# Non-local block: start-up load order and engine order, the order of the Vector step, and the placement of TensorE's softmax wait

A Trainium2 kernel in raw Bass, reviewed for correctness before it was run.

## The reference

~~~python
import numpy as np
import jax
import jax.numpy as jnp
def _softmax(x, axis=-1):
    return jax.nn.softmax(x, axis=axis)
def _gelu(x):
    return jax.nn.gelu(x, approximate=True)
def _silu(x):
    return jax.nn.silu(x)
def _sigmoid(x):
    return jax.nn.sigmoid(x)
def _layernorm(x, axis=-1, eps=1e-5):
    m = jnp.mean(x, axis=axis, keepdims=True)
    v = jnp.var(x, axis=axis, keepdims=True)
    return (x - m) / jnp.sqrt(v + eps)
def _scatter_add(tgt, idx, src, axis=0):
    return tgt.at[idx].add(src)
def _segment_sum(src, seg, n):
    return jax.ops.segment_sum(src, seg, n)
kernel_name = 'mk_conv_seq_d1_conv_nchw1024_6e6e71'
def setup_inputs(seed: int = 0):
    np.random.seed(seed)
    _w = jnp.asarray
    def _rec_inputs():
        import jax
        import jax.numpy as jnp
        _gk = jax.random.key(seed)
        x = -0.000125 + 0.9999 * jax.random.normal(jax.random.fold_in(_gk, 1), (32, 1024, 32, 32), jnp.float32)
        return x
    x = _rec_inputs()
    def _L0_conv_setup():
        import jax, jax.numpy as jnp
        import numpy as np
        HPLANES = 256
        def _maxpool2(x):
            B, C, H, W = x.shape
            return x.reshape(B, C, H // 2, 2, W // 2, 2).max(axis=(3, 5))
        key = jax.random.key(seed)
        ks = jax.random.split(key, 5)
        B, C, H, W = (32, 1024, 32, 32)
        hp = HPLANES
        std = 0.01
        return {'x': jax.random.normal(ks[0], (B, C, H, W), jnp.float32), 'theta_w': jax.random.normal(ks[1], (hp, C), jnp.float32) * std, 'theta_b': jnp.zeros((hp,), jnp.float32), 'phi_w': jax.random.normal(ks[2], (hp, C), jnp.float32) * std, 'phi_b': jnp.zeros((hp,), jnp.float32), 'g_w': jax.random.normal(ks[3], (hp, C), jnp.float32) * std, 'g_b': jnp.zeros((hp,), jnp.float32), 'z_w': jax.random.normal(ks[4], (C, hp), jnp.float32) * std, 'z_b': jnp.zeros((C,), jnp.float32)}
    _L0_conv_all = _L0_conv_setup()
    _L0_conv_in = {k: v for k, v in _L0_conv_all.items() if k in ('theta_w', 'theta_b', 'phi_w', 'phi_b', 'g_w', 'g_b', 'z_w', 'z_b', )}
    del _L0_conv_all
    return {
        "x": x,
        "L0_conv_theta_w": _L0_conv_in["theta_w"],
        "L0_conv_theta_b": _L0_conv_in["theta_b"],
        "L0_conv_phi_w": _L0_conv_in["phi_w"],
        "L0_conv_phi_b": _L0_conv_in["phi_b"],
        "L0_conv_g_w": _L0_conv_in["g_w"],
        "L0_conv_g_b": _L0_conv_in["g_b"],
        "L0_conv_z_w": _L0_conv_in["z_w"],
        "L0_conv_z_b": _L0_conv_in["z_b"],
    }
def reference(x, L0_conv_theta_w, L0_conv_theta_b, L0_conv_phi_w, L0_conv_phi_b, L0_conv_g_w, L0_conv_g_b, L0_conv_z_w, L0_conv_z_b):
    import jax
    import jax.numpy as jnp
    def _L0_conv_ref(x, theta_w, theta_b, phi_w, phi_b, g_w, g_b, z_w, z_b):
        import jax, jax.numpy as jnp
        import numpy as np
        HPLANES = 256
        def _maxpool2(x):
            B, C, H, W = x.shape
            return x.reshape(B, C, H // 2, 2, W // 2, 2).max(axis=(3, 5))
        B, C, H, W = x.shape
        hp = theta_w.shape[0]
        q = jnp.einsum('bchw,dc->bdhw', x, theta_w) + theta_b[None, :, None, None]
        q = q.reshape(B, hp, H * W)
        xpool = _maxpool2(x)
        k = jnp.einsum('bchw,dc->bdhw', xpool, phi_w) + phi_b[None, :, None, None]
        k = k.reshape(B, hp, -1)
        v = jnp.einsum('bchw,dc->bdhw', xpool, g_w) + g_b[None, :, None, None]
        v = v.reshape(B, hp, -1)
        qk = jnp.einsum('bdn,bdm->bnm', q, k) * hp ** (-0.5)
        p = jax.nn.softmax(qk, axis=-1)
        vp = jnp.einsum('bdm,bnm->bdn', v, p)
        vp = vp.reshape(B, hp, H, W)
        out = jnp.einsum('bdhw,cd->bchw', vp, z_w) + z_b[None, :, None, None]
        return out + x
    def _gn(v, G=32, eps=1e-5):
        B_, C_, H_, W_ = v.shape
        g = v.reshape(B_, G, C_ // G, H_, W_)
        m = jnp.mean(g, axis=(2, 3, 4), keepdims=True)
        s = jnp.var(g, axis=(2, 3, 4), keepdims=True)
        return ((g - m) / jnp.sqrt(s + eps)).reshape(v.shape)
    def _ln_c(v, eps=1e-6):
        m = jnp.mean(v, axis=1, keepdims=True)
        s = jnp.var(v, axis=1, keepdims=True)
        return (v - m) / jnp.sqrt(s + eps)
    def _ln_t(v, eps=1e-5):
        m = jnp.mean(v, axis=-1, keepdims=True)
        s = jnp.var(v, axis=-1, keepdims=True)
        return (v - m) / jnp.sqrt(s + eps)
    def _to_tokens(v):
        B_, C_, H_, W_ = v.shape
        return v.reshape(B_, C_, H_ * W_).transpose(0, 2, 1)
    def _from_tokens(t, like):
        B_, C_, H_, W_ = like.shape
        return t.transpose(0, 2, 1).reshape(B_, C_, H_, W_)
    x = _L0_conv_ref(x, L0_conv_theta_w, L0_conv_theta_b, L0_conv_phi_w, L0_conv_phi_b, L0_conv_g_w, L0_conv_g_b, L0_conv_z_w, L0_conv_z_b)
    return x
_drawn_inputs = setup_inputs
def setup_inputs(seed=0):
    import zlib
    import numpy as np
    out = dict(_drawn_inputs(seed))
    spreads = {'L0_conv_theta_b': (0.0, 0.8),
     'L0_conv_phi_b': (0.0, 0.8),
     'L0_conv_g_b': (0.0, 0.467),
     'L0_conv_z_b': (0.0, 0.1)}
    factors = {'L0_conv_theta_w': 8.0, 'L0_conv_phi_w': 8.0}
    for name, (base, spread) in spreads.items():
        noise = np.random.default_rng([zlib.crc32(name.encode()), seed]).standard_normal(out[name].shape)
        drawn = base * np.exp(spread * noise) if base else spread * noise
        out[name] = jnp.asarray(drawn.astype(out[name].dtype))
    for name, factor in factors.items():
        out[name] = (out[name] * factor).astype(out[name].dtype)
    return out
~~~

## The kernel before

This version passed the check below.

~~~python
import concourse.bass as bass
from concourse import mybir
from contextlib import ExitStack
P = 128
Q = 32
IMAGES = 32
C = 1024
D = 256
SIDE = 32
N = SIDE * SIDE
M = N // 4
KT = C // P
DT = D // P
MT = M // P
H = N // 2
MH = M // 2
NT = H // P
HALVES = 2 * IMAGES
BUFS = 4
TURNS = (HALVES - 1) // BUFS
CH = 4
KC = KT // CH
SCALE = float(D) ** -0.5
STORES = 4
OS = KT // STORES
PIECES = 4
WP = KT * D // PIECES
THETA, PHI, G, Z = range(4)
TH_B, PH_B, G_B, Z_B = 0, DT, 2 * DT, 3 * DT
NB = 3 * DT + KT
HI, LO = 0, 1
PRODUCTS = ((HI, HI), (HI, LO), (LO, HI))
def non_local_block(nc, x, theta_wt, phi_wt, g_wt, z_wt, biases, out):
    f32 = mybir.dt.float32
    f32r = mybir.dt.float32r
    ALU = mybir.AluOpType
    ACT = mybir.ActivationFunctionType
    AX = mybir.AxisListType
    x_v = x.rearrange("(u i) (k p) (j n) -> i j u p k n", i=BUFS // 2, p=P, j=2)
    out_v = out.rearrange("b (k p) (j n) -> b j p k n", p=P, j=2)
    weights_dram = [w.rearrange("(c k p) d -> c p k d", c=PIECES, p=P) for w in (theta_wt, phi_wt, g_wt)]
    z_dram = z_wt.rearrange("(t p) (c n) -> t c p n", p=P, n=WP)
    with ExitStack() as ctx:
        def sb(name, shape, dt):
            return ctx.enter_context(nc.sbuf_tensor(name, shape, dt))
        def sem(name):
            return ctx.enter_context(nc.semaphore(name))
        theta = [sb(f"theta_{s}", [P, KT, D], f32r) for s in ("hi", "lo")]
        phi = [sb(f"phi_{s}", [P, KT, D], f32r) for s in ("hi", "lo")]
        gw = [sb(f"g_{s}", [P, KT, D], f32r) for s in ("hi", "lo")]
        zw = [sb(f"z_{s}", [P, DT, C], f32r) for s in ("hi", "lo")]
        weights = [theta, phi, gw, zw]
        bias = sb("bias", [P, NB], f32)
        phi_bias = sb("phi_bias", [P, DT], f32)
        xb = [sb(f"x{i}", [P, KT, H], f32) for i in range(BUFS)]
        xs = [sb(f"x_split_{s}", [P, KT, H], f32r) for s in ("hi", "lo")]
        rowmax = sb("rowmax", [P, KC * H // 2], f32)
        pooled = sb("pooled", [P, KT, MH], f32)
        xp = [sb(f"xp_{s}", [P, KT, M], f32r) for s in ("hi", "lo")]
        q = [sb(f"q_{s}", [P, DT, H], f32r) for s in ("hi", "lo")]
        k = [sb(f"k_{s}", [P, DT, M], f32r) for s in ("hi", "lo")]
        vt = [sb(f"vt_{s}", [P, MT, D], f32r) for s in ("hi", "lo")]
        probs = sb("probs", [P, NT, M], f32)
        negmax = sb("negmax", [P, NT], f32)
        rowsum = sb("rowsum", [P, NT], f32)
        rowinv = sb("rowinv", [P, NT], f32)
        pt_raw = sb("pt_raw", [P, MT, H], f32)
        pt = [sb(f"pt_{s}", [P, MT, H], f32r) for s in ("hi", "lo")]
        att = [sb(f"att_{s}", [P, DT, H], f32r) for s in ("hi", "lo")]
        bank = [ctx.enter_context(nc.psum_tensor(f"bank{i}", [P, 512], f32)) for i in range(8)]
        q_bank = bank[0:2]
        s_bank = bank[2:4]
        a_bank = bank[4:6]
        o_bank = [bank[6], bank[7], bank[2], bank[3]]
        k_bank, v_bank = bank[6], bank[7]
        w_loaded = [[sem(f"w_loaded{i}{p}") for p in range(PIECES)] for i in range(len(weights))]
        bias_loaded = sem("bias_loaded")
        x_loaded = [[sem(f"x_loaded{i}{c}") for c in range(CH)] for i in range(BUFS)]
        stored = sem("stored")
        w_hi = sem("w_hi")
        w_ready = sem("w_ready")
        phi_bias_ready = sem("phi_bias_ready")
        x_hi = sem("x_hi")
        x_ready = sem("x_ready")
        x_used = sem("x_used")
        rowmax_done = sem("rowmax_done")
        pooled_done = sem("pooled_done")
        xp_hi = sem("xp_hi")
        xp_ready = sem("xp_ready")
        q_done = sem("q_done")
        q_hi = sem("q_hi")
        q_ready = sem("q_ready")
        k_done = sem("k_done")
        k_hi = sem("k_hi")
        k_ready = sem("k_ready")
        v_done = sem("v_done")
        v_hi = sem("v_hi")
        v_ready = sem("v_ready")
        s_done = sem("s_done")
        max_ready = sem("max_ready")
        exp_done = sem("exp_done")
        inv_done = sem("inv_done")
        p_ready = sem("p_ready")
        pt_raw_done = sem("pt_raw_done")
        pt_hi = sem("pt_hi")
        pt_ready = sem("pt_ready")
        a_done = sem("a_done")
        att_hi = sem("att_hi")
        att_ready = sem("att_ready")
        o_done = sem("o_done")
        o_ready = sem("o_ready")
        def raw(t):
            return t.bitcast(f32)
        def flat(t):
            return t[:, :, :].rearrange("p a b -> p (a b)")
        def piece(i, p, part):
            return flat(weights[i][part])[:, p * WP:(p + 1) * WP]
        def staged(i, p):
            at = (i % 2 * PIECES + p) * WP
            return flat(xb[2 + i // 2])[:, at:at + WP]
        def load_weights(eng, i):
            for p in range(PIECES):
                if i == Z:
                    src, dst = z_dram[p // (PIECES // DT), p % (PIECES // DT)], staged(i, p)
                else:
                    src, dst = weights_dram[i][p], staged(i, p).rearrange("p (k d) -> p k d", d=D)
                eng.dma_start(dst, src).then_inc(w_loaded[i][p], 16)
        def steps(eng, step):
            step(0, 0)
            with eng.Fori(0, TURNS) as turn:
                for s in range(1, BUFS + 1):
                    step(turn, s)
            for s in range(1, BUFS):
                step(TURNS, s)
        def is_first(turn, s):
            return s == 0
        def exists(turn, s, ahead):
            return not isinstance(turn, int) or BUFS * turn + s + ahead < HALVES
        def upto(turn, s, each, more):
            return turn * (BUFS * each) + (s * each + more)
        def image_of(turn, s, more=0):
            return turn * (BUFS // 2) + (s // 2 + more)
        block = ctx.enter_context(nc.Block())
        @block.sync
        def _(sp):
            def load(buf, turn):
                for c in range(CH):
                    ks = slice(c * KC, (c + 1) * KC)
                    sp.dma_start(xb[buf][:, ks, :], x_v[buf // 2, buf % 2, turn, :, ks, :]).then_inc(x_loaded[buf][c], 16)
            load(0, 0)
            load(1, 0)
            for i in (PHI, G, Z):
                load_weights(sp, i)
            sp.wait_ge(w_ready, (PHI + 1) * PIECES)
            load(2, 0)
            sp.wait_ge(w_ready, (Z + 1) * PIECES)
            load(3, 0)
            def store(turn, s):
                for g in range(STORES):
                    sp.wait_ge(o_ready, upto(turn, s, KT, (g + 1) * OS))
                    ks = slice(g * OS, (g + 1) * OS)
                    sp.dma_start(out_v[image_of(turn, s), s % 2, :, ks, :], xb[s % BUFS][:, ks, :]).then_inc(stored, 16)
                if exists(turn, s, BUFS):
                    sp.wait_ge(stored, upto(turn, s, 16 * STORES, 16 * STORES))
                    load(s % BUFS, turn + 1)
            def step(turn, s):
                if not is_first(turn, s):
                    store(turn, s - 1)
            steps(sp, step)
            store(TURNS, BUFS - 1)
            sp.wait_ge(stored, HALVES * STORES * 16)
        @block.scalar
        def _(act):
            load_weights(act, THETA)
            act.dma_start(bias[:, :], biases).then_inc(bias_loaded, 16)
            def hi_weights(i, p):
                act.wait_ge(w_loaded[i][p], 16)
                nc.scalar.activation(piece(i, p, HI), staged(i, p), ACT.Copy,
                                     scale=SCALE if i == PHI else 1.0).then_inc(w_hi, 1)
            def hi_x(turn, s, c):
                ks = slice(c * KC, (c + 1) * KC)
                act.wait_ge(x_loaded[s % BUFS][c], turn * 16 + 16 * (s // BUFS + 1))
                nc.scalar.activation(xs[HI][:, ks, :], xb[s % BUFS][:, ks, :], ACT.Copy).then_inc(x_hi, 1)
            def hi_pooled(turn, s):
                act.wait_ge(pooled_done, upto(turn, s, CH, CH))
                nc.scalar.activation(xp[HI][:, :, (s % 2) * MH:(s % 2 + 1) * MH], pooled[:, :, :], ACT.Copy).then_inc(xp_hi, 1)
            def hi_q(turn, s):
                for m in range(DT):
                    if m < DT - 1:
                        act.wait_ge(q_done, upto(turn, s, DT - 1, m + 1))
                    else:
                        act.wait_ge(x_used, upto(turn, s, CH, CH))
                    nc.scalar.activation(q[HI][:, m, :], q_bank[m][:, :], ACT.Identity,
                                         bias=bias[:, TH_B + m:TH_B + m + 1]).then_inc(q_hi, 1)
            def hi_k(image):
                act.wait_ge(k_done, image + 1)
                for m in range(DT):
                    nc.scalar.activation(k[HI][:, m, :], k_bank[:, m * M:(m + 1) * M], ACT.Identity,
                                         bias=phi_bias[:, m:m + 1]).then_inc(k_hi, 1)
            def hi_att(turn, s):
                for m in range(DT):
                    act.wait_ge(a_done, upto(turn, s, DT, m + 1))
                    nc.scalar.activation(att[HI][:, m, :], a_bank[m][:, :], ACT.Identity,
                                         bias=bias[:, G_B + m:G_B + m + 1]).then_inc(att_hi, 1)
            for c in range(CH):
                hi_weights(THETA, c)
                hi_x(0, 0, c)
            hi_pooled(0, 0)
            hi_pooled(0, 1)
            for p in range(PIECES):
                hi_weights(PHI, p)
            act.wait_ge(bias_loaded, 16)
            hi_q(0, 0)
            for p in range(PIECES):
                hi_weights(G, p)
            for c in range(CH):
                act.wait_ge(x_used, c + 1)
                hi_x(0, 1, c)
            for p in range(PIECES):
                hi_weights(Z, p)
            act.wait_ge(phi_bias_ready, 1)
            hi_k(0)
            def step(turn, s):
                def hi_x_ahead(c):
                    if exists(turn, s, 2):
                        act.wait_ge(x_used, upto(turn, s + 1, CH, c + 1))
                        hi_x(turn, s + 2, c)
                if not is_first(turn, s):
                    hi_att(turn, s - 1)
                if s % 2 == 0:
                    act.wait_ge(v_done, image_of(turn, s, 1))
                    nc.scalar.activation(flat(vt[HI]), v_bank[:, :], ACT.Copy).then_inc(v_hi, 1)
                for i in range(NT):
                    if i % 2 == 0:
                        act.wait_ge(max_ready, upto(turn, s, 2, i // 2 + 1))
                    nc.scalar.activation(probs[:, i, :], s_bank[i // 2][:, (i % 2) * M:(i % 2 + 1) * M], ACT.Exp,
                                         bias=negmax[:, i:i + 1], accum_out=rowsum[:, i:i + 1]).then_inc(exp_done, 1)
                act.wait_ge(inv_done, upto(turn, s, 1, 1))
                for i in range(NT):
                    nc.scalar.activation(probs[:, i, :], probs[:, i, :], ACT.Copy, scale=rowinv[:, i:i + 1]).then_inc(p_ready, 1)
                for c in (0, 1, 2):
                    hi_x_ahead(c)
                if exists(turn, s, 1):
                    hi_q(turn, s + 1)
                act.wait_ge(pt_raw_done, upto(turn, s, P // Q, P // Q))
                nc.scalar.activation(flat(pt[HI]), flat(pt_raw), ACT.Copy).then_inc(pt_hi, 1)
                if exists(turn, s, 2):
                    if s % 2 == 0:
                        act.wait_ge(v_done, image_of(turn, s, 1))
                    hi_pooled(turn, s + 2)
                hi_x_ahead(3)
                if s % 2 and exists(turn, s, 1):
                    hi_k(image_of(turn, s, 1))
            steps(act, step)
            hi_att(TURNS, BUFS - 1)
        @block.gpsimd
        def _(pool):
            def lo_x(turn, s, c):
                ks = slice(c * KC, (c + 1) * KC)
                pool.wait_ge(x_hi, upto(turn, s, CH, c + 1))
                nc.gpsimd.tensor_tensor(xs[LO][:, ks, :], xb[s % BUFS][:, ks, :], raw(xs[HI][:, ks, :]),
                                        ALU.subtract).then_inc(x_ready, 1)
            for h in range(2):
                for c in range(CH):
                    lo_x(0, h, c)
            def step(turn, s):
                ahead = exists(turn, s, 2)
                for c in (0, 1, 2) if ahead else ():
                    lo_x(turn, s + 2, c)
                pool.wait_ge(pt_hi, upto(turn, s, 1, 1))
                nc.gpsimd.tensor_tensor(flat(pt[LO]), flat(pt_raw), raw(flat(pt[HI])), ALU.subtract).then_inc(pt_ready, 1)
                if ahead:
                    ms = slice((s % 2) * MH, (s % 2 + 1) * MH)
                    pool.wait_ge(xp_hi, upto(turn, s + 2, 1, 1))
                    nc.gpsimd.tensor_tensor(xp[LO][:, :, ms], pooled[:, :, :], raw(xp[HI][:, :, ms]),
                                            ALU.subtract).then_inc(xp_ready, 1)
                    lo_x(turn, s + 2, 3)
            steps(pool, step)
        @block.vector
        def _(dve):
            def lo_weights(i, p):
                dve.wait_ge(w_hi, i * PIECES + p + 1)
                nc.vector.scalar_tensor_tensor(out=piece(i, p, LO), in0=staged(i, p),
                                               scalar=SCALE if i == PHI else 1.0, in1=raw(piece(i, p, HI)),
                                               op0=ALU.mult, op1=ALU.subtract).then_inc(w_ready, 1)
            def max_pool(turn, s, c):
                ks = slice(c * KC, (c + 1) * KC)
                dve.wait_ge(x_loaded[s % BUFS][c], turn * 16 + 16 * (s // BUFS + 1))
                if not (is_first(turn, s) and c == 0):
                    dve.wait_ge(pooled_done, upto(turn, s, CH, c))
                rows = xb[s % BUFS][:, ks, :].rearrange("p k (r two w) -> p (k r) two w", two=2, w=SIDE)
                nc.vector.tensor_tensor(rowmax[:, :].rearrange("p (r w) -> p r w", w=SIDE), rows[:, :, 0, :],
                                        rows[:, :, 1, :], ALU.max).then_inc(rowmax_done, 1)
                dve.wait_ge(rowmax_done, upto(turn, s, CH, c + 1))
                cols = rowmax[:, :].rearrange("p (w two) -> p w two", two=2)
                nc.vector.tensor_tensor(flat(pooled)[:, c * KC * MH:(c + 1) * KC * MH], cols[:, :, 0], cols[:, :, 1],
                                        ALU.max).then_inc(pooled_done, 1)
            def lo_q(turn, s):
                for m in range(DT):
                    dve.wait_ge(q_hi, upto(turn, s, DT, m + 1))
                    nc.vector.scalar_tensor_tensor(out=q[LO][:, m, :], in0=q_bank[m][:, :],
                                                   scalar=bias[:, TH_B + m:TH_B + m + 1], in1=raw(q[HI][:, m, :]),
                                                   op0=ALU.add, op1=ALU.subtract).then_inc(q_ready, 1)
            def lo_k(image):
                dve.wait_ge(k_hi, image * DT + DT)
                for m in range(DT):
                    nc.vector.scalar_tensor_tensor(out=k[LO][:, m, :], in0=k_bank[:, m * M:(m + 1) * M],
                                                   scalar=phi_bias[:, m:m + 1], in1=raw(k[HI][:, m, :]),
                                                   op0=ALU.add, op1=ALU.subtract).then_inc(k_ready, 1)
            def lo_att(turn, s):
                for m in range(DT):
                    dve.wait_ge(att_hi, upto(turn, s, DT, m + 1))
                    nc.vector.scalar_tensor_tensor(out=att[LO][:, m, :], in0=a_bank[m][:, :],
                                                   scalar=bias[:, G_B + m:G_B + m + 1], in1=raw(att[HI][:, m, :]),
                                                   op0=ALU.add, op1=ALU.subtract).then_inc(att_ready, 1)
            def transpose_probs():
                for b in range(P // Q):
                    for a in range(P // Q):
                        src = probs[a * Q:(a + 1) * Q, :, :].rearrange("p i (t b m) -> p i t b m", t=MT, m=Q)[:, :, :, b, :]
                        dst = pt_raw[b * Q:(b + 1) * Q, :, :].rearrange("p t (i a n) -> p i t a n", i=NT, n=Q)[:, :, :, a, :]
                        last = nc.vector.transpose(dst, src)
                    last.then_inc(pt_raw_done, 1)
            def finish(turn, s):
                for i in range(KT):
                    dve.wait_ge(o_done, upto(turn, s, KT, i + 1))
                    tile = xb[s % BUFS][:, i, :]
                    nc.vector.scalar_tensor_tensor(out=tile, in0=o_bank[i % 4][:, :], scalar=bias[:, Z_B + i:Z_B + i + 1],
                                                   in1=tile, op0=ALU.add, op1=ALU.add).then_inc(o_ready, 1)
            for c in range(CH):
                lo_weights(THETA, c)
                max_pool(0, 0, c)
            for h in range(2):
                if h == 1:
                    for c in range(CH):
                        max_pool(0, 1, c)
                ms = slice(h * MH, (h + 1) * MH)
                dve.wait_ge(xp_hi, h + 1)
                nc.vector.tensor_tensor(xp[LO][:, :, ms], pooled[:, :, :], raw(xp[HI][:, :, ms]),
                                        ALU.subtract).then_inc(xp_ready, 1)
            for p in range(PIECES):
                lo_weights(PHI, p)
            dve.wait_ge(bias_loaded, 16)
            nc.vector.tensor_scalar(phi_bias[:, :], bias[:, PH_B:PH_B + DT], SCALE, None,
                                    ALU.mult).then_inc(phi_bias_ready, 1)
            lo_q(0, 0)
            for i in (G, Z):
                for p in range(PIECES):
                    lo_weights(i, p)
            dve.wait_ge(phi_bias_ready, 1)
            lo_k(0)
            def step(turn, s):
                def pool_ahead(c):
                    if exists(turn, s, 2):
                        max_pool(turn, s + 2, c)
                if not is_first(turn, s):
                    lo_att(turn, s - 1)
                if s % 2 == 0:
                    dve.wait_ge(v_hi, image_of(turn, s, 1))
                    nc.vector.tensor_tensor(flat(vt[LO]), v_bank[:, :], raw(flat(vt[HI])), ALU.subtract).then_inc(v_ready, 1)
                for b in range(2):
                    dve.wait_ge(s_done, upto(turn, s, 2, b + 1))
                    nc.vector.tensor_reduce(negmax[:, 2 * b:2 * b + 2], s_bank[b][:, :].rearrange("p (i m) -> p i m", m=M),
                                            AX.X, ALU.max, negate=True).then_inc(max_ready, 1)
                if exists(turn, s, 2):
                    dve.wait_ge(xp_ready, upto(turn, s + 1, 1, 1))
                pool_ahead(0)
                dve.wait_ge(exp_done, upto(turn, s, NT, NT))
                nc.vector.reciprocal(rowinv[:, :], rowsum[:, :]).then_inc(inv_done, 1)
                pool_ahead(1)
                dve.wait_ge(p_ready, upto(turn, s, NT, NT))
                transpose_probs()
                pool_ahead(2)
                pool_ahead(3)
                if exists(turn, s, 1):
                    lo_q(turn, s + 1)
                if not is_first(turn, s):
                    finish(turn, s - 1)
                if s % 2 and exists(turn, s, 1):
                    lo_k(image_of(turn, s, 1))
            steps(dve, step)
            lo_att(TURNS, BUFS - 1)
            finish(TURNS, BUFS - 1)
        @block.tensor
        def _(pe):
            def product(dst, stationary, moving, start, stop):
                for n, (a, b) in enumerate(PRODUCTS):
                    last = nc.tensor.matmul(dst, stationary(a), moving(b), start=start and n == 0,
                                            stop=stop and n == len(PRODUCTS) - 1)
                return last
            def project_q(turn, s, c):
                pe.wait_ge(x_ready, upto(turn, s, CH, c + 1))
                for m in range(DT):
                    for kt in range(c * KC, (c + 1) * KC):
                        last = product(q_bank[m][:, :], lambda a: theta[a][:, kt, m * P:(m + 1) * P],
                                       lambda b: xs[b][:, kt, :], kt == 0, kt == KT - 1)
                    if c == CH - 1 and m < DT - 1:
                        last.then_inc(q_done, 1)
                last.then_inc(x_used, 1)
            def project_k():
                for m in range(DT):
                    for kt in range(KT):
                        last = product(k_bank[:, m * M:(m + 1) * M], lambda a: phi[a][:, kt, m * P:(m + 1) * P],
                                       lambda b: xp[b][:, kt, :], kt == 0, kt == KT - 1)
                last.then_inc(k_done, 1)
            def project_v():
                for m in range(MT):
                    for kt in range(KT):
                        last = product(v_bank[:, m * D:(m + 1) * D], lambda a: xp[a][:, kt, m * P:(m + 1) * P],
                                       lambda b: gw[b][:, kt, :], kt == 0, kt == KT - 1)
                last.then_inc(v_done, 1)
            def project_out(turn, s):
                pe.wait_ge(att_ready, upto(turn, s, DT, DT))
                for i in range(KT):
                    if i >= 4:
                        pe.wait_ge(o_ready, upto(turn, s, KT, i - 3))
                    for m in range(DT):
                        last = product(o_bank[i % 4][:, :], lambda a: zw[a][:, m, i * P:(i + 1) * P],
                                       lambda b: att[b][:, m, :], m == 0, m == DT - 1)
                    last.then_inc(o_done, 1)
            for c in range(CH):
                pe.wait_ge(w_ready, THETA * PIECES + c + 1)
                project_q(0, 0, c)
            pe.wait_ge(w_ready, (PHI + 1) * PIECES)
            pe.wait_ge(xp_ready, 2)
            project_k()
            pe.wait_ge(w_ready, (G + 1) * PIECES)
            project_v()
            pe.wait_ge(w_ready, (Z + 1) * PIECES)
            def step(turn, s):
                pe.wait_ge(k_ready, image_of(turn, s, 1) * DT)
                pe.wait_ge(q_ready, upto(turn, s, DT, DT))
                for i in range(NT):
                    for m in range(DT):
                        last = product(s_bank[i // 2][:, (i % 2) * M:(i % 2 + 1) * M],
                                       lambda a: q[a][:, m, i * P:(i + 1) * P], lambda b: k[b][:, m, :],
                                       m == 0, m == DT - 1)
                    if i % 2:
                        last.then_inc(s_done, 1)
                if exists(turn, s, 1):
                    for c in range(CH):
                        project_q(turn, s + 1, c)
                pe.wait_ge(v_ready, image_of(turn, s, 1))
                pe.wait_ge(exp_done, upto(turn, s, NT, NT))
                if not is_first(turn, s):
                    project_out(turn, s - 1)
                ahead = s % 2 and exists(turn, s, 1)
                if ahead:
                    pe.wait_ge(xp_ready, upto(turn, s + 2, 1, 1))
                    pe.wait_ge(o_ready, upto(turn, s - 1, KT, 5))
                    project_k()
                pe.wait_ge(pt_ready, upto(turn, s, 1, 1))
                for m in range(DT):
                    for mt in range(MT):
                        last = product(a_bank[m][:, :], lambda a: vt[a][:, mt, m * P:(m + 1) * P],
                                       lambda b: pt[b][:, mt, :], mt == 0, mt == MT - 1)
                    last.then_inc(a_done, 1)
                if ahead:
                    pe.wait_ge(o_ready, upto(turn, s - 1, KT, 6))
                    project_v()
                if not is_first(turn, s):
                    pe.wait_ge(o_ready, upto(turn, s - 1, KT, KT))
            steps(pe, step)
            project_out(TURNS, BUFS - 1)
def kernel(x, L0_conv_theta_w, L0_conv_theta_b, L0_conv_phi_w, L0_conv_phi_b, L0_conv_g_w, L0_conv_g_b,
           L0_conv_z_w, L0_conv_z_b):
    import numpy as np
    import concourse.bacc as bacc
    from concourse.bass_utils import run_bass_kernel_spmd
    def columns(b):
        return np.asarray(b).reshape(-1, P).T
    x = np.asarray(x)
    arrays = {
        "x": np.ascontiguousarray(x.reshape(IMAGES, C, N)),
        "theta_wt": np.ascontiguousarray(np.asarray(L0_conv_theta_w).T),
        "phi_wt": np.ascontiguousarray(np.asarray(L0_conv_phi_w).T),
        "g_wt": np.ascontiguousarray(np.asarray(L0_conv_g_w).T),
        "z_wt": np.ascontiguousarray(np.asarray(L0_conv_z_w).T),
        "biases": np.ascontiguousarray(np.concatenate(
            [columns(L0_conv_theta_b), columns(L0_conv_phi_b), columns(L0_conv_g_b), columns(L0_conv_z_b)], axis=1)),
    }
    nc = bacc.Bacc("TRN2", target_bir_lowering=False, num_devices=1, dynamic_dma_scratch_size=1024)
    f32 = mybir.dt.float32
    args = [nc.dram_tensor(name, a.shape, f32, kind="ExternalInput").ap() for name, a in arrays.items()]
    out = nc.dram_tensor("out", (IMAGES, C, N), f32, kind="ExternalOutput").ap()
    non_local_block(nc, *args, out)
    result = run_bass_kernel_spmd(nc, [arrays], core_ids=[0])
    return result.results[0]["out"].reshape(x.shape)
~~~

## The change

The change shortens start-up by putting the theta pieces on the SP queue, interleaved with the first x chunks that are consumed beside them, and by moving the phi split earlier on ScalarE and VectorE. In each step VectorE takes the softmax reciprocal before it pools ahead. It also splits the next q before the last pooling chunk, so ScalarE and TensorE are released sooner. TensorE begins the output projection while the softmax still reads the score banks, and waits for the exponentials only before the first output tile that reuses a score bank.

~~~diff
--- before.py
+++ after.py
@@ -117,10 +117,10 @@
             return flat(weights[i][part])[:, p * WP:(p + 1) * WP]
         def staged(i, p):
             at = (i % 2 * PIECES + p) * WP
             return flat(xb[2 + i // 2])[:, at:at + WP]
-        def load_weights(eng, i):
-            for p in range(PIECES):
+        def load_weights(eng, i, ps=range(PIECES)):
+            for p in ps:
                 if i == Z:
                     src, dst = z_dram[p // (PIECES // DT), p % (PIECES // DT)], staged(i, p)
                 else:
                     src, dst = weights_dram[i][p], staged(i, p).rearrange("p (k d) -> p k d", d=D)
@@ -142,13 +142,15 @@
             return turn * (BUFS // 2) + (s // 2 + more)
         block = ctx.enter_context(nc.Block())
         @block.sync
         def _(sp):
-            def load(buf, turn):
-                for c in range(CH):
+            def load(buf, turn, cs=range(CH)):
+                for c in cs:
                     ks = slice(c * KC, (c + 1) * KC)
                     sp.dma_start(xb[buf][:, ks, :], x_v[buf // 2, buf % 2, turn, :, ks, :]).then_inc(x_loaded[buf][c], 16)
-            load(0, 0)
+            for c in range(CH):
+                load_weights(sp, THETA, (c,))
+                load(0, 0, (c,))
             load(1, 0)
             for i in (PHI, G, Z):
                 load_weights(sp, i)
             sp.wait_ge(w_ready, (PHI + 1) * PIECES)
@@ -170,9 +172,8 @@
             store(TURNS, BUFS - 1)
             sp.wait_ge(stored, HALVES * STORES * 16)
         @block.scalar
         def _(act):
-            load_weights(act, THETA)
             act.dma_start(bias[:, :], biases).then_inc(bias_loaded, 16)
             def hi_weights(i, p):
                 act.wait_ge(w_loaded[i][p], 16)
                 nc.scalar.activation(piece(i, p, HI), staged(i, p), ACT.Copy,
@@ -205,11 +206,11 @@
             for c in range(CH):
                 hi_weights(THETA, c)
                 hi_x(0, 0, c)
             hi_pooled(0, 0)
-            hi_pooled(0, 1)
             for p in range(PIECES):
                 hi_weights(PHI, p)
+            hi_pooled(0, 1)
             act.wait_ge(bias_loaded, 16)
             hi_q(0, 0)
             for p in range(PIECES):
                 hi_weights(G, p)
@@ -332,14 +333,14 @@
             for h in range(2):
                 if h == 1:
                     for c in range(CH):
                         max_pool(0, 1, c)
+                    for p in range(PIECES):
+                        lo_weights(PHI, p)
                 ms = slice(h * MH, (h + 1) * MH)
                 dve.wait_ge(xp_hi, h + 1)
                 nc.vector.tensor_tensor(xp[LO][:, :, ms], pooled[:, :, :], raw(xp[HI][:, :, ms]),
                                         ALU.subtract).then_inc(xp_ready, 1)
-            for p in range(PIECES):
-                lo_weights(PHI, p)
             dve.wait_ge(bias_loaded, 16)
             nc.vector.tensor_scalar(phi_bias[:, :], bias[:, PH_B:PH_B + DT], SCALE, None,
                                     ALU.mult).then_inc(phi_bias_ready, 1)
             lo_q(0, 0)
@@ -360,20 +361,20 @@
                 for b in range(2):
                     dve.wait_ge(s_done, upto(turn, s, 2, b + 1))
                     nc.vector.tensor_reduce(negmax[:, 2 * b:2 * b + 2], s_bank[b][:, :].rearrange("p (i m) -> p i m", m=M),
                                             AX.X, ALU.max, negate=True).then_inc(max_ready, 1)
+                dve.wait_ge(exp_done, upto(turn, s, NT, NT))
+                nc.vector.reciprocal(rowinv[:, :], rowsum[:, :]).then_inc(inv_done, 1)
                 if exists(turn, s, 2):
                     dve.wait_ge(xp_ready, upto(turn, s + 1, 1, 1))
                 pool_ahead(0)
-                dve.wait_ge(exp_done, upto(turn, s, NT, NT))
-                nc.vector.reciprocal(rowinv[:, :], rowsum[:, :]).then_inc(inv_done, 1)
                 pool_ahead(1)
                 dve.wait_ge(p_ready, upto(turn, s, NT, NT))
                 transpose_probs()
                 pool_ahead(2)
-                pool_ahead(3)
                 if exists(turn, s, 1):
                     lo_q(turn, s + 1)
+                pool_ahead(3)
                 if not is_first(turn, s):
                     finish(turn, s - 1)
                 if s % 2 and exists(turn, s, 1):
                     lo_k(image_of(turn, s, 1))
@@ -407,11 +408,13 @@
                     for kt in range(KT):
                         last = product(v_bank[:, m * D:(m + 1) * D], lambda a: xp[a][:, kt, m * P:(m + 1) * P],
                                        lambda b: gw[b][:, kt, :], kt == 0, kt == KT - 1)
                 last.then_inc(v_done, 1)
-            def project_out(turn, s):
+            def project_out(turn, s, scores_waited):
                 pe.wait_ge(att_ready, upto(turn, s, DT, DT))
                 for i in range(KT):
+                    if i == 2 and not scores_waited:
+                        pe.wait_ge(exp_done, upto(turn, s + 1, NT, NT))
                     if i >= 4:
                         pe.wait_ge(o_ready, upto(turn, s, KT, i - 3))
                     for m in range(DT):
                         last = product(o_bank[i % 4][:, :], lambda a: zw[a][:, m, i * P:(i + 1) * P],
@@ -439,11 +442,10 @@
                 if exists(turn, s, 1):
                     for c in range(CH):
                         project_q(turn, s + 1, c)
                 pe.wait_ge(v_ready, image_of(turn, s, 1))
-                pe.wait_ge(exp_done, upto(turn, s, NT, NT))
-                if not is_first(turn, s):
-                    project_out(turn, s - 1)
+                if not is_first(turn, s):
+                    project_out(turn, s - 1, False)
                 ahead = s % 2 and exists(turn, s, 1)
                 if ahead:
                     pe.wait_ge(xp_ready, upto(turn, s + 2, 1, 1))
                     pe.wait_ge(o_ready, upto(turn, s - 1, KT, 5))
@@ -459,9 +461,9 @@
                     project_v()
                 if not is_first(turn, s):
                     pe.wait_ge(o_ready, upto(turn, s - 1, KT, KT))
             steps(pe, step)
-            project_out(TURNS, BUFS - 1)
+            project_out(TURNS, BUFS - 1, True)
 def kernel(x, L0_conv_theta_w, L0_conv_theta_b, L0_conv_phi_w, L0_conv_phi_b, L0_conv_g_w, L0_conv_g_b,
            L0_conv_z_w, L0_conv_z_b):
     import numpy as np
     import concourse.bacc as bacc
~~~

## The check

The check is the build for the chip, then a run in the instruction-level simulator with its race detector on. The run must end, and the outputs must be finite and agree with the reference within bounds. The ways it can end:

A. it passes
B. a data race: two accesses to the same memory (SBUF, PSUM or DRAM) that nothing orders, a PSUM bank conflict among them
C. a semaphore race: a wait that different increments can meet, or an increment or clear that is not ordered with a wait and can change what the wait sees
D. deadlock or hang: instructions wait on each other for ever, whether the build finds the cycle, the simulator stops, or the run times out
E. NaN or inf turns up in an output or on the way
F. wrong values: finite, but they differ from the reference by more than the check allows
G. a read of memory that was never written or still holds another tile's data, or an access out of bounds
H. the build refuses the kernel: no space, an operand or instruction that the hardware rules do not allow, or a check of the builder such as low-precision accumulation
I. the chip stops the program with an error

## The review, before the run

**TensorE's `exp_done` wait (highest risk).** `o_bank = [bank[6], bank[7], bank[2], bank[3]]`, so output tiles 0 and 1 now run without the wait.
- Bank 6 was last read by `hi_k`/`lo_k`. TensorE opens the step with `pe.wait_ge(k_ready, image_of(turn, s, 1) * DT)`.
- Bank 7 was last read by the two vt splits. `pe.wait_ge(v_ready, image_of(turn, s, 1))` still precedes the projection, and `v_ready` follows `v_hi`.
- Earlier output tiles in both banks are closed by the `o_ready … KT, KT` wait that ends each step.

Tile 2 is the first write to `bank[2]`, a score bank. The call passes `s - 1`, so `upto(turn, s + 1, NT, NT)` inside gives 16·turn + 4s + 4, the same value as the old wait. The fourth exponential follows both `max_ready` increments, so VectorE's reads of both score banks are covered too. Tile 3 and `bank[3]` come after the same wait.

**Steps that lose the wait.** Step (0,0) has no projection and now never waits on `exp_done`. The next writer of banks 2 and 3 is step (0,1), after `pe.wait_ge(pt_ready, …)`. The chain exp → `inv_done` → `p_ready` → `pt_raw_done` → `pt_hi` → `pt_ready` orders that write. The final `project_out(TURNS, BUFS - 1, True)` also follows `pt_ready` of step 63.

**Cycles through TensorE.** Tile 2 needs exp(s), which needs only scores(s), `lo_att(s-1)` and vt, all independent of this projection. Tile 4 needs `finish(s-1)`, which VectorE reaches after `lo_q(s+1)`. That needs `project_q(s+1)`, which TensorE issued earlier. No cycle.

**`pool_ahead(3)` after `lo_q(s+1)`.** ScalarE runs `hi_q(s+1)` before `hi_pooled(s+2)`, so VectorE waits on something ScalarE issues earlier. `hi_q(s+1)` needs four x chunks whose last one was split in step s-1. In the base case, step 0, all of x(0,1) was issued at start-up. `project_k` on odd steps waits for `xp_ready(s+2)`, and nothing on that path waits for `project_k`. `lo_k` stays last.

**Reciprocal moved up.** `rowsum` is complete at `exp_done`. `rowinv` of the previous step was read by ScalarE before the exponentials now waited for. `pooled` is still guarded by `xp_ready(s+1)` before `pool_ahead(0)`.

**Start-up.**
- ScalarE now runs: theta/x0, pooled 0, phi, pooled 1.
- VectorE now runs: theta/pool 0, xp low 0, pool(0,1), phi low, xp low 1.
- The phi highs need only loads that SP issues without waiting. `hi_pooled(0,1)` needs `pooled_done` 8, which VectorE reaches before the phi lows. `xp_hi` 2 follows. No cycle.
- `w_hi` and `w_ready` still count theta 1–4, phi 5–8, G 9–12, Z 13–16. TensorE's waits at c+1, 8, 12 and 16 and SP's at 8 and 16 keep their meaning.
- TensorE still waits `xp_ready` ≥ 2 before `project_k`. The Pool's first increment of that semaphore needs `xp_hi` 3, which follows VectorE's two.

**Staging.** Theta uses columns 0–2047 of `xb[2]` and phi 2048–4095. `load(2, 0)` waits for `w_ready` 8, after both the ScalarE and VectorE reads. Each `w_loaded[i][p]` receives one 16. The per-chunk calls issue each theta piece and x0 chunk once.

**Other buffers.** q, k, vt, pt, xs, xp and att keep their guards. `att` is overwritten only after `a_done(s)`, which TensorE issues after reading the older `att`. `finish(s-1)` and `max_pool(s+2, 3)` touch different xb buffers.

**Numerics, build.** Operands, shapes and accumulation order are unchanged. The new wait uses the same register expression form as its neighbours.

The place that deserves the least trust is the tile-2 wait in `project_out`; the index and the bank map both check out.

Chances: A 93%, B 3%, C 1%, D 1.5%, E 0.2%, F 0.5%, G 0.3%, H 0.4%, I 0.1%.

Forecast: A.

## The result

The version passed the check.

## Which parts matter

Each of these was run through the same check:

- the change without its part at lines 364 to 368 (from `if exists(turn, s, 2):`) of the kernel before: passed the check

## Why

It passes because every wait that moved still stands before the first access it has to cover, and no engine now waits for work queued behind its own wait. The run of the whole change shows the pass. The explanations below come from the code.

**Output projection and score banks.** `o_bank = [bank[6], bank[7], bank[2], bank[3]]`. Tiles 0 and 1 therefore write banks 6 and 7, and tile 2 is the first to reach a score bank.
- Bank 6 is free because `pe.wait_ge(k_ready, image_of(turn, s, 1) * DT)` opens the step. Bank 7 is free because `pe.wait_ge(v_ready, image_of(turn, s, 1))` stayed in front of the projection. The `o_ready` wait that ends every step with a projection also closes the output tiles of the step before in both banks.
- The call is `project_out(turn, s - 1, False)`. Inside it, `upto(turn, s + 1, NT, NT)` therefore gives 16·turn + 4s + 4 for the caller's s, the same value as the removed line.
- All four exponentials are finished at that value, and the fourth follows both `max_ready` increments. Both of the engines that read the scores are done with banks 2 and 3.

Three slips here would have broken it (not run).
- Without the `+ 1`, the wait covers only the previous step's exponentials. Tile 2 could then overwrite bank 2 while ScalarE still reads it.
- Placing the wait at `i == 3` leaves tile 2 open in the same way.
- Passing `False` in the last call asks for 16·15 + 4·4 + 4 = 260. Only 64·4 = 256 increments ever come, so TensorE would wait for ever.

**Steps without the wait.** The first step has no projection and no longer waits for `exp_done`. The scores of the next step come after `pe.wait_ge(pt_ready, …)`. That lies behind the exponentials through `inv_done`, `p_ready`, `pt_raw_done` and `pt_hi`.

**Last pooling chunk.** `pool_ahead(3)` now follows `lo_q`, but it still stands before `lo_k`. ScalarE issues `hi_q` before `hi_pooled`, so `lo_q` does not wait on the delayed chunk.

Moving it on past `lo_k` would close a cycle (not run).
- In VectorE's code, `lo_k` would stand before `pool_ahead(3)`. In ScalarE's code, `hi_pooled` stands before `hi_k`.
- At step (0, 1), `lo_k(1)` waits for `k_hi` 4, which only `hi_k` gives. ScalarE would be held earlier, at `pooled_done` 16, with the sixteenth increment behind VectorE's wait.

**Start-up.** ScalarE runs phi before pooled half 1. VectorE runs `max_pool(0, 1, c)`, then the phi lows, then the second subtraction.
- `hi_pooled(0, 1)` needs `pooled_done` 8, which VectorE gives before it waits for any phi high.
- The phi highs need only loads that SP issues without a wait.
- Both engines still go through the weights as theta, phi, G, Z, so the thresholds of `w_hi` and `w_ready` keep their meaning. `load(2, 0)` still waits for `w_ready` 8, which covers both weights staged in `xb[2]`.

**Reciprocal.** `rowsum` is complete at `exp_done`. VectorE waited for `p_ready` in the previous step, so ScalarE has finished with the old `rowinv`. The run without lines 364 to 368 also passed, so the rest of the change does not depend on this move.

No run isolates the tile-2 wait, the start-up order or the `pool_ahead(3)` move. Whether any part saves time is not shown.

## On a chip

The simulator pass does not show the speed the change is after, and nothing shown measures it. The skill page "PSUM — Partial Sum Buffer" says that two engines in one bank and quadrant at once raise an error on the chip; by the code, TensorE's early tiles use banks 6 and 7 while the softmax uses banks 2 and 3, so the waits should avoid that. A chip run is not shown.

## The review in hindsight

The forecast of A was right. The deciding step was to work out the new wait's value under the shifted argument: "The call passes `s - 1`, so `upto(turn, s + 1, NT, NT)` inside gives 16·turn + 4s + 4, the same value as the old wait." Together with the bank map, this shows that tile 2 is the first write that needs the wait.

The review also looked at the step that lost the wait altogether and closed it with the chain to `pt_ready`. The review ties no other part of the change to the reciprocal move, and the run without that move agrees.

One thing is thin. For the last call the review says only that it follows `pt_ready` of step 63, which shows that the wait can be left out. It does not say that it must be: with `False` the threshold would be 260 against 256 increments.

## What to carry to other kernels

When a wait moves into a helper, recompute its threshold with the arguments the helper really receives, and compare it with the total number of increments at the last call. When a wait moves later, list the banks written before it, name the waits that free each one from all its earlier readers, and check the trips in which the moved wait no longer runs. When work is reordered on one engine, check that nothing now ahead of it waits on another engine that is itself held up for the delayed work.
